# A change to a kernel

A Trainium2 kernel in raw Bass. Each change is traced through the code before it is run; then its result is given, and at the end why.

## The inputs

From the reference program:

~~~python
kernel_name = 'mk_flamingo_gated_d1_seqx_r2_308a24'
~~~

The reference program's inputs, by name, type and shape:

~~~text
x: float32 [4, 1024, 512]
ctx_768: float32 [4, 2048, 384]
g_xattn: float32 [1]
g_ffn: float32 [1]
L0_xattn_Wq: float32 [512, 512]
L0_xattn_bq: float32 [512]
L0_xattn_Wk: float32 [384, 512]
L0_xattn_bk: float32 [512]
L0_xattn_Wv: float32 [384, 512]
L0_xattn_bv: float32 [512]
L0_xattn_Wo: float32 [512, 512]
L0_xattn_bo: float32 [512]
L0_ffn_ln_gamma: float32 [512]
L0_ffn_ln_beta: float32 [512]
L0_ffn_fc1_q: int32 [512, 2048]
L0_ffn_fc1_scales: float32 [4, 2048]
L0_ffn_fc1_bias: float32 [2048]
L0_ffn_fc2_q: int32 [2048, 512]
L0_ffn_fc2_scales: float32 [16, 512]
L0_ffn_fc2_bias: float32 [512]
~~~

## The kernel

This version passes the check below. Parts that the changes do not touch are left out, as marked.

~~~python
from contextlib import ExitStack
import concourse.bass as bass
from concourse import mybir
ALU = mybir.AluOpType
ACT = mybir.ActivationFunctionType
AX_X = mybir.AxisListType.X
F32 = mybir.dt.float32
F32R = mybir.dt.float32r
I32 = mybir.dt.int32
P = 128
BANK = 512
HEADS = 16
D = 32
# ... lines 14 to 16 left out
def need(eng, sem, value):
    if isinstance(value, int) and value <= 0:
        return
    eng.wait_ge(sem, value)
# ... lines 21 to 23 left out
def at(base, slot, lag, unroll, total):
    item = unroll * base + (slot - lag)
    if isinstance(item, int) and not 0 <= item < total:
        return None
    return item
def run_steps(eng, step, total, unroll, first=1, last=0, tail=0):
    bodies = total // unroll
    for base in range(first):
        for slot in range(unroll):
            step(base, slot)
    with eng.Fori(first, bodies - last) as base:
        for slot in range(unroll):
            step(base, slot)
    for s in range((bodies - last) * unroll, total + tail):
        step(s // unroll, s % unroll)
# ... lines 39 to 41 left out
        self.ps = ctx.enter_context(nc.psum_tensor("ps", [P, 8, BANK], F32))
    def sb(self, ctx, name, shape, dt=F32):
        return ctx.enter_context(self.nc.sbuf_tensor(name, shape, dt))
    def sem(self, ctx, name):
        return ctx.enter_context(self.nc.semaphore(name))
# ... lines 47 to 54 left out
def project_queries(k, A, x, wq, bq, qT_d):
    nc, ps = k.nc, k.ps
    B, SQ, C = x.shape
    KT = C // P
    CH = B * SQ // BANK
    PER = SQ // BANK
    TT = BANK // P
    SCALE = float(D) ** -0.5
    x_rows = x.rearrange("b (t p) c -> (b t) p c", p=P)
    with ExitStack() as ctx:
        sb = lambda name, shape, dt=F32: k.sb(ctx, "pq_" + name, shape, dt)
        sem = lambda name: k.sem(ctx, "pq_" + name)
# ... lines 67 to 72 left out
        x_in = [sb(f"x_in{i}", [P, TT, C]) for i in range(2)]
# ... lines 74 to 91 left out
        norm_done = sem("norm_done")
# ... lines 93 to 191 left out
        def _(dve):
            def step(base, slot):
# ... lines 194 to 200 left out
                if (s := at(base, slot, 0, 2, CH)) is not None:
# ... lines 202 to 212 left out
                    for t in range(TT):
                        dve.tensor_scalar(x_in[slot][:, t, :], x_in[slot][:, t, :], meanvar[:, t, 0:1],
                                          rstd[:, t:t + 1], ALU.subtract, ALU.mult).then_inc(norm_done, 1)
                if (c := at(base, slot, 2, 2, CH)) is not None:
                    need(dve, q_stored[slot], 32 * base - 32)
                    for m in range(KT):
                        dve.wait_ge(qhi_done, KT * c + m + 1)
                        hi = q_hi[slot][:, m, :].bitcast(F32)
                        dve.scalar_tensor_tensor(q_lo[slot][:, m, :], ps[:, 4 + m, :], bias[:, m:m + 1], hi,
                                                 ALU.add, ALU.subtract).then_inc(qlo_done, 1)
                        need(dve, finite_done, KT * c + m)
                        dve.scalar_tensor_tensor(A["not_finite"][:, :], hi, 0.0, A["not_finite"][:, :], ALU.mult,
                                                 ALU.add).then_inc(finite_done, 1)
            dve.wait_ge(w_in, 32)
            dve.wait_ge(const, 6)
            dve.tensor_scalar(w[:, :, :], w[:, :, :], SCALE, None, ALU.mult).then_inc(setup, 1)
            dve.tensor_scalar(bias[:, :], bias_raw[:, :], SCALE, None, ALU.mult).then_inc(setup, 1)
# ... lines 230 to 234 left out
def project_keys_values(k, A, ctx_in, wk, bk, wv, bv, kT_d, v_d):
    nc, ps = k.nc, k.ps
    B, SK, CK = ctx_in.shape
    C = wk.shape[1]
    KT, MT = CK // P, C // P
    CH = B * SK // BANK
    PER = SK // BANK
    TT = BANK // P
    OUT = MT + TT
    rows = ctx_in.rearrange("b (t p) c -> (b t) p c", p=P)
    with ExitStack() as ctx:
        sb = lambda name, shape, dt=F32: k.sb(ctx, "kv_" + name, shape, dt)
        sem = lambda name: k.sem(ctx, "kv_" + name)
# ... lines 248 to 276 left out
        stored = [sem(f"stored{i}") for i in range(2)]
# ... lines 278 to 288 left out
        def _(sp):
            def step(base, slot):
# ... lines 291 to 295 left out
                if (c := at(base, slot, 1, PER, CH)) is not None:
# ... lines 297 to 300 left out
                    for part, kk in ((0, k_hi), (1, k_lo)):
                        dst = kT_d[part][bass.ds(C * batch, C), BANK * chunk:BANK * (chunk + 1)]
                        sp.dma_start(dst.rearrange("(m p) n -> p m n", p=P), kk[par][:, :, :].bitcast(F32)) \
                            .then_inc(stored[par], 16)
                    need(sp, v_done, TT * (c + 1))
                    dst = v_d[bass.ds(HEADS * batch, HEADS), :, TT * D * chunk:TT * D * (chunk + 1)]
                    sp.dma_start(dst.rearrange("h p n -> p h n"), v_out[par][:, :, :]).then_inc(stored[par], 16)
# ... lines 308 to 311 left out
            sp.dma_start(v_bias[:, :], bv.partition_broadcast(P)).then_inc(w_in, 16)
            run_steps(sp, step, CH, PER, first=1, tail=1)
            for i in range(2):
                sp.wait_ge(stored[i], 48 * (CH // 2))
# ... lines 316 to 355 left out
        def _(act):
            def step(base, slot):
                if (s := at(base, slot, 0, 2, CH)) is not None:
                    need(act, kv_done, OUT * (s - 1))
                    for kt in range(KT):
                        need(act, c_turned, KT * s + kt + 1)
                        act.activation(cT_hi[slot][:, kt, :], ps[:, kt, :], ACT.Identity).then_inc(chi_done, 1)
# ... lines 363 to 373 left out
        def _(dve):
            def step(base, slot):
# ... lines 376 to 381 left out
                if (c := at(base, slot, 1, 2, CH)) is not None:
                    par = (slot - 1) % 2
                    need(dve, stored[par], 48 * (base + (slot - 1) // 2))
                    for m in range(MT):
                        dve.wait_ge(khi_done, MT * c + m + 1)
                        hi = k_hi[par][:, m, :].bitcast(F32)
                        dve.scalar_tensor_tensor(k_lo[par][:, m, :], ps[:, 4 + m, :], k_bias[:, m:m + 1], hi,
                                                 ALU.add, ALU.subtract).then_inc(klo_done, 1)
                        need(dve, finite_done, MT * c + m)
                        dve.scalar_tensor_tensor(A["not_finite"][:, :], hi, 0.0, A["not_finite"][:, :], ALU.mult,
                                                 ALU.add).then_inc(finite_done, 1)
# ... lines 393 to 410 left out
            dve.tensor_reduce(ends[:, 3:4], A["not_finite"][:, :], AX_X, ALU.add).then_inc(path, 1)
# ... lines 412 to 418 left out
            dve.tensor_tensor(pick[:, 0:1], found[:, 0:1], found[:, 1:2], ALU.mult).then_inc(path, 1)
            dve.wait_ge(path, 7)
            dve.tensor_scalar(pick[:, 1:2], pick[:, 0:1], (0.99 * CLAMP / D) ** 2, None, ALU.is_gt).then_inc(path, 1)
            dve.tensor_scalar(pick[:, 2:3], found[:, 2:3], -CLAMP, CLAMP, ALU.mult, ALU.add).then_inc(path, 1)
            dve.wait_ge(path, 9)
            dve.tensor_tensor(A["clip_path"][:, :], pick[:, 1:2], found[:, 2:3], ALU.max).then_inc(path, 1)
            dve.wait_ge(path_pe, 2)
# ... lines 426 to 432 stand in the diff
    HALVES = SQ // BANK
    QT = BANK // P
    PER_HEAD = HALVES * QT
    UNROLL = 2 * PER_HEAD
# ... lines 437 to 444 stand in the diff
    assert SK == 4 * BANK and HALVES == 2 and KVT == 16
    def lagged(base, slot, lag):
        if at(base, slot, lag, UNROLL, STEPS) is None:
            return None, None
        return BODY * base + (slot - lag) // QT, (slot - lag) % QT
    def key_bank(lane, job):
        return 4 + (17 * lane + job) % 2
    with ExitStack() as ctx:
        sb = lambda name, shape, dt=F32: k.sb(ctx, "at_" + name, shape, dt)
        sem = lambda name: k.sem(ctx, "at_" + name)
        k_stack = [sb(f"k_stack{i}", [P, SK], F32R) for i in range(2)]
        q_stack = [sb(f"q_stack{i}", [P, SQ], F32R) for i in range(2)]
        v_head = [sb(f"v_head{i}", [P, KVT, D]) for i in range(2)]
        probT = [sb(f"probT{i}", [P, KVT, BANK]) for i in range(2)]
        gp_sum = [sb(f"gp_sum{i}", [P, 2, BANK]) for i in range(2)]
        total = sb("total", [P, 2, BANK])
        half_max = sb("half_max", [P, BODY * QT, 2])
# ... lines 462 to 469 stand in the diff
        clipped = sb("clipped", [P, 2 * BANK])
        wide = sb("wide", [P, 2, QT, P], F32R)
# ... lines 472 to 486 left out
        total_done = sem("total_done")
        pv_done = sem("pv_done")
# ... lines 489 to 496 stand in the diff
            with eng.If(clipping > 0):
                steps(eng, True)
            with eng.Else():
                steps(eng, False)
        @block.gpsimd
        def _(pool):
# ... lines 503 to 509 stand in the diff
                for i in range(1, GP_ADDS):
                    pool.wait_ge(exp_done, KVT * unit + 2 * i + 4)
                    pool.wait_ge(gp_added, GP_ADDS * unit + i)
                    pool.tensor_tensor(gp_sum[lane % 2][:, :, :], gp_sum[lane % 2][:, :, :],
                                       pairs[:, 2 * i + 2:2 * i + 4, :], ALU.add).then_inc(gp_added, 1)
            pool.memset(ones[:, :], 1.0).then_inc(const, 1)
# ... lines 516 to 518 left out
        def _(sp):
            def step(base, slot):
                if (n := at(base, slot, 0, 2, N_HEADS)) is not None:
                    need(sp, tile_done, HALVES * KVT * (n - 1))
                    r = bass.ds(D * n, D)
                    for g in range(3):
                        rows = slice(D * g, D * (g + 1))
                        sp.dma_start(q_stack[slot][rows, :].bitcast(F32), qT_d[g // 2][r, :]) \
                            .then_inc(qk_loaded[slot], 16)
                        sp.dma_start(k_stack[slot][rows, :].bitcast(F32), kT_d[g % 2][r, :]) \
                            .then_inc(qk_loaded[slot], 16)
# ... lines 530 to 536 stand in the diff
                rows = slice(P * (slot % PER_HEAD), P * (slot % PER_HEAD + 1))
                need(pe, max_done, 2 * (s - 1) + half + 1)
                for n in (2 * half, 2 * half + 1):
                    mm = pe.matmul(ps[:, n, :], q_stack[par][0:PARTS, rows],
                                   k_stack[par][0:PARTS, BANK * n:BANK * (n + 1)], start=True, stop=True)
                mm.then_inc(score_done, 1)
            def keys(base, slot, i):
                unit, r = lagged(base, slot, KEYS)
                if unit is None:
                    return
                lane = (slot - KEYS) // QT % BODY
                kv = 4 * r + i
                par, rows = lane // HALVES, PARTS if clipping else PARTS + 2
                if kv == 0:
                    pe.wait_ge(row_copied, unit + 1)
                if kv == KVT - 1:
                    if at(base, slot, KEYS - QT, UNROLL, STEPS) is not None:
                        pe.wait_ge(row_copied, unit + 2)
                else:
                    need(pe, exp_done, KVT * unit + kv - (0 if kv == ROW_AT else 1))
                q = BANK * (lane % HALVES)
                pe.matmul(ps[:, key_bank(lane, kv if kv < ROW_AT else kv + 1), :],
                          k_stack[par][0:rows, P * kv:P * (kv + 1)], q_stack[par][0:rows, q:q + BANK],
                          start=True, stop=True).then_inc(tile_done, 1)
            def turn_maxima(base, slot):
                if (slot - ROW) % QT or at(base, slot, ROW, UNROLL, STEPS) is None:
                    return
                unit, lane = BODY * base + (slot - ROW) // QT, (slot - ROW) // QT
                bank = key_bank(lane - 1, ROW_AT)
                pe.wait_ge(split_done, (5 if clipping else 3) * (unit + 1))
                need(pe, exp_done, KVT * (unit - 1) + ROW_AT - 1)
                for t in range(QT):
                    cols = slice(P * t, P * (t + 1))
                    if clipping:
                        for part in range(2):
                            mm = pe.matmul(ps[:, bank, cols], wide[:, part, t, :], ident_r[:, :],
                                           start=(part == 0), stop=(part == 1))
                    else:
                        mm = pe.matmul(ps[0:2, bank, cols], neg_hi[:, t, :], ident_r[:, :],
                                       start=True, stop=True)
                mm.then_inc(row_turned, 1)
            def values(base, slot):
# ... lines 579 to 583 left out
                pe.wait_ge(exp_done, KVT * unit + 4 * r + 4)
                if r == 0:
                    pe.wait_ge(v_loaded[head], 16 * (base if slot >= PV else base - 1) + 16)
                    need(pe, partial_done, unit)
                for g in range(4):
                    mm = pe.matmul(ps[D * g:D * (g + 1), 6, :], v_head[head][:, 4 * r + g, :],
                                   probT[lane % 2][:, 4 * r + g, :], start=(r == 0), stop=(r == QT - 1))
                if r == QT - 1:
                    mm.then_inc(pv_done, 1)
            def fold(base, slot):
                unit, r = lagged(base, slot, FOLD)
# ... lines 595 to 623 stand in the diff
            pe.wait_ge(const, 7)
            by_path(pe, pe_steps)
        def act_steps(act, clipping):
            def exps(base, slot, i):
                unit, r = lagged(base, slot, KEYS)
                if unit is None:
                    return
                lane = (slot - KEYS) // QT % BODY
                kv = 4 * r + i
# ... lines 633 to 639 stand in the diff
                else:
                    act.wait_ge(tile_done, KVT * unit + kv + 1)
                    src = ps[:, key_bank(lane, kv if kv < ROW_AT else kv + 1), :]
                act.activation(probT[lane % 2][:, kv, :], src, ACT.Exp).then_inc(exp_done, 1)
            def copy_maxima(base, slot):
                if (slot - ROW) % QT or at(base, slot, ROW, UNROLL, STEPS) is None:
# ... lines 646 to 649 left out
                if clipping:
                    need(act, shift_done, KVT * (unit - 1))
                    act.copy(neg_rows[lane % 2][:, :], ps[:, bank, :]).then_inc(row_copied, 1)
                else:
# ... lines 654 to 696 stand in the diff
                dst = half_max[:, slot, half:half + 1]
                src = ps[:, 2 * half:2 * half + 2, :].rearrange("p b n -> p (b n)")
                if clipping:
                    need(dve, max_done, 2 * s + half)
# ... lines 701 to 704 left out
            def split_maxima(base, slot):
                if (slot - ROW) % QT or at(base, slot, ROW, UNROLL, STEPS) is None:
                    return
                unit, first = BODY * base + (slot - ROW) // QT, (slot - ROW) % UNROLL
                n = 5 if clipping else 3
                pair = half_max[:, first:first + QT, :]
                dve.wait_ge(max_done, 2 * QT * (unit + 1))
# ... lines 712 to 719 left out
                dve.tensor_scalar(neg_hi[:, :, 0], row_max[:, :], -1.0, None, ALU.mult).then_inc(split_done, 1)
                dve.wait_ge(split_done, n * unit + 2)
                dve.scalar_tensor_tensor(neg_hi[:, :, 1], row_max[:, :], -1.0, neg_hi[:, :, 0].bitcast(F32),
                                         ALU.mult, ALU.subtract).then_inc(split_done, 1)
                if clipping:
                    dve.wait_ge(split_done, n * unit + 3)
                    for part in range(2):
                        dve.tensor_copy(wide[:, part, :, :], neg_hi[:, :, part:part + 1].bitcast(F32)
                                        .to_broadcast([P, QT, P])).then_inc(split_done, 1)
            def shift(base, slot, i):
# ... lines 730 to 741 left out
                dve.wait_ge(row_copied, unit + 1)
                dve.tensor_tensor(shifted[kv % 2][:, :], shifted[kv % 2][:, :], neg_rows[lane % 2][:, :],
                                  ALU.add).then_inc(shift_done, 1)
# ... lines 745 to 772 stand in the diff
                if s is not None:
                    maxima(slot, s, 0)
# ... lines 775 to 781 stand in the diff
                shift(base, slot, 3)
            run_steps(dve, step, STEPS, UNROLL, first=1, tail=GATHER)
        @block.vector
        def _(dve):
            dve.tensor_copy(ident_r[:, :], A["ident"][:, :]).then_inc(const, 1)
            dve.wait_ge(const, 3)
            for stack in k_stack:
                for n in range(SK // BANK // 2):
                    dve.tensor_copy(stack[PARTS:PARTS + 2, 2 * BANK * n:2 * BANK * (n + 1)].rearrange(
# ... lines 791 to 797 stand in the diff
    CH = B * SQ // BANK
    x_rows = x.rearrange("b (t p) c -> (b t) p c", p=P)
    PER = SQ // BANK
    with ExitStack() as ctx:
        sb = lambda name, shape, dt=F32: k.sb(ctx, "po_" + name, shape, dt)
        sem = lambda name: k.sem(ctx, "po_" + name)
        w_hi = sb("w_hi", [P, KT, C], F32R)
        w_lo = sb("w_lo", [P, KT, C], F32R)
# ... lines 806 to 822 stand in the diff
        tanh_done = sem("tanh_done")
        setup = sem("setup")
        passed = sem("passed")
        o_loaded = sem("o_loaded")
        x_loaded = [sem(f"x_loaded{i}") for i in range(2)]
        ohi_done = sem("ohi_done")
        olo_done = sem("olo_done")
        out_done = sem("out_done")
        biased = sem("biased")
# ... lines 832 to 835 left out
        x1_stored = [sem(f"x1_stored{i}") for i in range(2)]
        end = sem("end")
# ... lines 838 to 843 stand in the diff
        PIECES = flat[0][0].shape[1] // BANK
        PER_STEP = 2 * PIECES // CH
        assert flat[1][0].shape[1] // BANK == PIECES and PIECES == PER_STEP * CH // 2
        def piece(c, j):
            if isinstance(c, int) and c < CH // 2:
# ... lines 849 to 853 left out
        def _(pool):
            def step(base, slot):
                if (s := at(base, slot, 0, 2, CH)) is not None:
                    pool.wait_ge(x_loaded[slot], 16 * base + 16 + (16 if slot else 0))
                    pool.tensor_tensor(x_in[slot][:, :, :], x_in[slot][:, :, :],
                                       bias[:, :].unsqueeze(1).to_broadcast([P, TT, C]), ALU.add).then_inc(biased, 1)
            pool.wait_ge(setup, 3)
            run_steps(pool, step, CH, 2, first=1)
        @block.sync
# ... lines 863 to 872 stand in the diff
                    need(sp, stat_done, TT * (s - 1))
                    sp.dma_start(x_in[slot][:, :, :], x_rows[bass.ds(TT * s, TT)].rearrange("t p c -> p t c")) \
                        .then_inc(x_loaded[slot], 16)
                if (c := at(base, slot, 1, 2, CH)) is not None:
                    par = (slot - 1) % 2
# ... lines 878 to 887 stand in the diff
        @block.tensor
        def _(pe):
            def step(base, slot):
                if (c := at(base, slot, 1, 2, CH)) is not None:
                    par = (slot - 1) % 2
                    pe.wait_ge(ohi_done, KT * c + KT)
                    pe.wait_ge(olo_done, KT * c + KT)
                    for t in range(TT):
# ... lines 896 to 901 left out
                        mm.then_inc(out_done, 1)
            pe.wait_ge(setup, 2)
            run_steps(pe, step, CH, 2, first=2, tail=1)
        @block.scalar
        def _(act):
# ... lines 907 to 915 stand in the diff
                        wait_alone(act, weight_done, n + 1, passed)
                        act.activation(flat[layer][0][:, cols], weight[j % 2][:, :], ACT.Identity).then_inc(whi_done, 1)
            load_w2(act)
            act.wait_ge(w_in, 48)
            act.activation(tanhs[:, :], gates[:, :], ACT.Tanh).then_inc(tanh_done, 1)
            run_steps(act, step, CH, 2, first=2)
# ... lines 922 to 926 left out
        def _(dve):
            def split(s, j):
                layer, cols = piece(s, j)
# ... lines 930 to 932 left out
            def restore(s, j):
                layer, cols = piece(s, j)
                if isinstance(s, int) and s in (0, CH // 2) and j == 0:
                    dve.wait_ge((w1_loaded, w2_loaded)[layer], 32)
                if j == 0 and isinstance(s, int) is False:
                    dve.wait_ge(w2_loaded, 32)
                need(dve, wlo_done, PER_STEP * s + j - 1)
                dve.scalar_tensor_tensor(weight[j % 2][:, :], codes[layer][:, cols], -ZERO_POINT, scales[layer][:, cols],
                                         ALU.add, ALU.mult) \
                    .then_inc(weight_done, 1)
                if j > 0:
                    split(s, j - 1)
                if j == PER_STEP - 1:
# ... lines 946 to 955 stand in the diff
                        restore(s, j)
                if (c := at(base, slot, 1, 2, CH)) is not None:
                    par = (slot - 1) % 2
                    dve.wait_ge(biased, c + 1)
                    for t in range(TT):
                        dve.wait_ge(out_done, TT * c + t + 1)
                        dve.scalar_tensor_tensor(x_in[par][:, t, :], ps[:, 4 + t, :], tanhs[:, 0:1],
                                                 x_in[par][:, t, :], ALU.mult, ALU.add).then_inc(x1_done, 1)
                    need(dve, mv_done, TT * c)
                    for t in range(TT):
                        dve.wait_ge(x1_done, TT * c + t + 1)
                        dve.bn_stats(stats[:, t, :], x_in[par][:, t, :]).then_inc(stat_done, 1)
                    need(dve, kept, c)
                    for t in range(TT):
                        wait_alone(dve, stat_done, TT * c + t + 1, passed)
# ... lines 971 to 976 stand in the diff
            dve.tensor_tensor(w_lo[:, :, :], w_stage[:, :, :], w_hi[:, :, :].bitcast(F32), ALU.subtract) \
                .then_inc(setup, 1)
            dve.wait_ge(tanh_done, 1)
            dve.wait_ge(w_in, 48)
            dve.tensor_scalar(bias[:, :], bias[:, :], tanhs[:, 0:1], None, ALU.mult).then_inc(setup, 1)
# ... lines 982 to 988 left out
            dve.reciprocal(small[:, 2, :], small[:, 1, :]).then_inc(end, 1)
            dve.wait_ge(end, 4)
            dve.tensor_tensor(small[:, 3, :], small[:, 0, :], small[:, 2, :], ALU.mult).then_inc(root, 1)
            dve.wait_ge(root, 2)
            dve.tensor_tensor(small[:, 4, :], small[:, 3, :], small[:, 2, :], ALU.mult).then_inc(end, 1)
            dve.wait_ge(root, 3)
            dve.reciprocal(small[:, 5, :], A["root2"][:, :]).then_inc(end, 1)
            dve.wait_ge(end, 6)
            dve.tensor_tensor(A["norm12"][:, :], small[:, 2, :], small[:, 5, :], ALU.mult).then_inc(end, 1)
            dve.tensor_scalar(A["keep2"][:, :], A["root2"][:, :], tanhs[:, 1:2], None, ALU.mult).then_inc(end, 1)
            dve.tensor_scalar(A["half_gate"][:, :], tanhs[:, 1:2], 0.5, None, ALU.mult).then_inc(end, 1)
def feed_forward(k, A, x1_d, w1, w2, gamma, beta, b1, b2, out):
    nc, ps = k.nc, k.ps
    R, _, C = x1_d.shape
    KT, TT = C // P, BANK // P
    F = w1[0].shape[2]
    FT = F // P
    CH = R // TT
    UNROLL = 2 * FT
    STEPS = CH * FT
    LAG = 2
    out_rows = out.rearrange("b (t p) c -> (b t) p c", p=P)
    with ExitStack() as ctx:
        sb = lambda name, shape, dt=F32: k.sb(ctx, "ff_" + name, shape, dt)
        sem = lambda name: k.sem(ctx, "ff_" + name)
# ... lines 1014 to 1018 left out
        x_in = [sb(f"x_in{i}", [P, TT, C]) for i in range(2)]
# ... lines 1020 to 1044 left out
        out_done = sem("out_done")
        out_stored = [sem(f"out_stored{i}") for i in range(2)]
        block = ctx.enter_context(nc.Block())
        def next_chunk(base, slot, ahead=0):
# ... lines 1049 to 1051 left out
        def _(sp):
            def step(base, slot):
                c = 2 * base + slot
                sp.wait_ge(out_done, TT * c + TT)
# ... lines 1056 to 1067 left out
            sp.dma_start(b2_raw[:, :], b2.partition_broadcast(P)).then_inc(c_in, 16)
# ... lines 1069 to 1081 left out
        def _(pe):
            def step(base, slot):
# ... lines 1084 to 1097 left out
                if (e := at(base, slot, LAG, UNROLL, STEPS)) is not None:
# ... lines 1099 to 1101 left out
                    for t in range(TT):
                        if f == 0:
                            need(pe, out_done, TT * (chunk - 1) + t + 1)
                        cols = slice(P * t, P * (t + 1))
# ... lines 1106 to 1133 left out
        def _(pool):
            def step(base, slot):
                c = 2 * base + slot
                pool.wait_ge(kept_done, TT * c + TT)
                pool.tensor_tensor(x_in[slot][:, :, :], x_in[slot][:, :, :],
                                   b2_half[:, :].unsqueeze(1).to_broadcast([P, TT, C]), ALU.add).then_inc(base_done, 1)
# ... lines 1140 to 1142 left out
        def _(dve):
            def coefs(par, loads, c):
# ... lines 1145 to 1147 left out
                for i, src in enumerate(("mean1", "norm12", "keep2")):
                    dve.tensor_copy(coef[:, i, :], A[src][:, bass.ds(TT * c, TT)]).then_inc(coef_done, 1)
            def norm(par, c, t):
# ... lines 1151 to 1153 left out
                dve.tensor_scalar(normed[:, t, :], x_in[par][:, t, :], coef[:, 0, t:t + 1], coef[:, 1, t:t + 1],
                                  ALU.subtract, ALU.mult).then_inc(normed_done, 1)
                dve.wait_ge(normed_done, TT * c + t + 1)
                dve.scalar_tensor_tensor(x_in[par][:, t, :], normed[:, t, :], coef[:, 2, t:t + 1],
                                         x_in[par][:, t, :], ALU.mult, ALU.add).then_inc(kept_done, 1)
# ... lines 1159 to 1166 left out
            def step(base, slot):
# ... lines 1168 to 1184 left out
                if (slot - LAG) % FT == FT - 1 and at(base, slot, LAG, UNROLL, STEPS) is not None:
# ... lines 1186 to 1189 left out
                    for t in range(TT):
                        dve.scalar_tensor_tensor(x_in[par][:, t, :], ps[:, t, :], A["half_gate"][:, 0:1],
                                                 x_in[par][:, t, :], ALU.mult, ALU.add).then_inc(out_done, 1)
            dve.wait_ge(c_in, 64)
            dve.tensor_scalar(b2_half[:, :], b2_raw[:, :], A["half_gate"][:, 0:1], None, ALU.mult).then_inc(setup, 1)
# ... lines 1195 to 1203 left out
def loader(raw, codes, scales, loaded):
    def load(eng):
        eng.dma_start(raw[1][:, :, :], codes.rearrange("(k p) n -> p k n", p=P)).then_inc(loaded, 16)
        eng.dma_start(raw[0][:, :], scales.rearrange("k n -> (k n)").partition_broadcast(P)).then_inc(loaded, 16)
    return load
def gated_cross_attention_block(nc, x, ctx_768, g_xattn, g_ffn, wq, bq, wk, bk, wv, bv, wo, bo,
                                ln_gamma, ln_beta, fc1_q, fc1_scales, fc1_bias, fc2_q, fc2_scales, fc2_bias, out):
    B, SQ, C = x.shape
    SK = ctx_768.shape[1]
    F = fc1_q.shape[1]
    ROWS = B * SQ // P
    def dram(name, shape):
        return nc.dram_tensor(name, shape, F32, kind="Internal").ap()
    qT_d = [dram(f"qT_{part}", (B * C, SQ)) for part in ("hi", "lo")]
# ... lines 1218 to 1223 stand in the diff
        A = {name: k.sb(ctx, name, shape, dt) for name, shape, dt in (
            ("ident", [P, P], F32), ("fold", [P, D], F32), ("clip_path", [1, 1], I32), ("clip_high", [P, 1], F32),
            ("clip_low", [P, 1], F32), ("mean1", [P, ROWS], F32), ("root2", [P, ROWS], F32),
            ("norm12", [P, ROWS], F32), ("keep2", [P, ROWS], F32), ("half_gate", [P, 1], F32))}
        with ExitStack() as bounds:
            A |= {name: k.sb(bounds, name, [P, BANK]) for name in ("q_sq_sum", "k_sq_sum", "not_finite")}
            project_queries(k, A, x, wq, bq, qT_d)
# ... lines 1231 to 1239 stand in the diff
        'L0_xattn_Wv', 'L0_xattn_bv', 'L0_xattn_Wo', 'L0_xattn_bo', 'L0_ffn_ln_gamma', 'L0_ffn_ln_beta',
        'L0_ffn_fc1_q', 'L0_ffn_fc1_scales', 'L0_ffn_fc1_bias', 'L0_ffn_fc2_q', 'L0_ffn_fc2_scales',
        'L0_ffn_fc2_bias']
# ... lines 1243 to 1254 left out
    for i, (shape, dtype) in enumerate(_OUTS):
# ... lines 1256 to 1261 left out
~~~

## The check

Each version is built for the chip and then run in the instruction-level simulator with its race detector on. The run must end, and the outputs must be finite and agree with the reference within bounds. A version can fail by a data race, a semaphore race, a deadlock, NaN or inf, wrong values, a read of memory that it has not written, or a refusal by the build. The simulator fills memory that was never written with NaN and refuses most reads of bytes that still belong to an earlier tile.

## Change 1, to the kernel above

~~~diff
--- before.py
+++ after.py
@@ -426,7 +426,7 @@
             dve.tensor_copy(A["clip_high"][:, :], ps[:, 1, 0:1]).then_inc(path, 1)
             dve.wait_ge(path, 11)
             dve.tensor_scalar(A["clip_low"][:, :], A["clip_high"][:, :], -1.0, None, ALU.mult).then_inc(path, 1)
-def attend(k, A, shape, qT_d, kT_d, v_d, oT_d, load_w1):
+def attend(k, A, shape, qT_d, kT_d, v_d, oT_d, sum_d, load_w1):
     nc, ps = k.nc, k.ps
     B, SQ, SK = shape
     N_HEADS = B * HEADS
@@ -437,8 +437,7 @@
     BODY = UNROLL // QT
     STEPS = N_HEADS * PER_HEAD
     KVT = SK // P
-    ROW, KEYS, PV, PART, FOLD, GATHER = 4, 5, 6, 9, 12, 13
-    NORM_SLOT, STORE_SLOT = 10, 12
+    ROW, KEYS, PV, PART, FOLD, GATHER = 4, 5, 6, 9, 12, 14
     GP_ADDS = 5
     PARTS = 3 * D
     ROW_AT = KVT - 2
@@ -462,8 +461,7 @@
         row_max = sb("row_max", [P, QT])
         neg_hi = sb("neg_hi", [P, QT, 2], F32R)
         partial = sb("partial", [P, BANK])
-        gathered = [sb(name, [P, BANK]) for name in ("o_raw", "sum_a", "sum_b")]
-        o_out = sb("o_out", [P, BANK])
+        result = [sb(f"result{i}", [P, BANK]) for i in range(2)]
         ident_r = sb("ident_r", [P, P], F32R)
         ones = sb("ones", [P, D])
         ones_wide = sb("ones_wide", [P, BANK])
@@ -489,8 +487,7 @@
         partial_done = sem("partial_done")
         fold_done = sem("fold_done")
         gather_done = sem("gather_done")
-        norm_done = sem("norm_done")
-        o_stored = sem("o_stored")
+        stored = sem("stored")
         block = ctx.enter_context(nc.Block())
         def by_path(eng, steps):
             clipping = eng.value_load(A["clip_path"][0:1, 0:1], min_val=0, max_val=1)
@@ -503,7 +500,7 @@
             def step(base, lane):
                 unit = BODY * base + lane
                 pairs = probT[lane % 2]
-                need(pool, total_done, 2 * (unit - 1))
+                need(pool, fold_done, unit - 1)
                 pool.wait_ge(exp_done, KVT * unit + 4)
                 pool.tensor_tensor(gp_sum[lane % 2][:, :, :], pairs[:, 0:2, :], pairs[:, 2:4, :], ALU.add) \
                     .then_inc(gp_added, 1)
@@ -530,7 +527,16 @@
                     need(sp, pv_done, HALVES * (n - 1))
                     sp.dma_start(v_head[slot][:, :, :].rearrange("p t d -> p (t d)"),
                                  v_d[bass.ds(n, 1)].rearrange("h p n -> (h p) n")).then_inc(v_loaded[slot], 16)
-            run_steps(sp, step, N_HEADS, 2, first=2)
+                if (n := at(base, slot, 2, 2, N_HEADS)) is not None:
+                    for half in range(HALVES):
+                        sp.wait_ge(gather_done, HALVES * n + half + 1)
+                        cols = slice(BANK * half, BANK * (half + 1))
+                        sp.dma_start(oT_d[bass.ds(D * n, D), cols], result[half][0:D, :]).then_inc(stored, 16)
+                        for i in range(3):
+                            sp.dma_start(sum_d[i][bass.ds(n, 1), cols], result[half][D * (i + 1):D * (i + 1) + 1, :]) \
+                                .then_inc(stored, 16)
+            run_steps(sp, step, N_HEADS, 2, first=2, tail=2)
+            sp.wait_ge(stored, 64 * HALVES * N_HEADS)
         def pe_steps(pe, clipping):
             def scores(slot, s, half):
                 par = slot // PER_HEAD
@@ -595,29 +601,28 @@
                 if unit is None or r:
                     return
                 lane = (slot - FOLD) // QT % BODY
-                need(pe, gather_done, 3 * unit)
+                need(pe, gather_done, unit)
                 pe.wait_ge(partial_done, unit + 1)
                 pe.wait_ge(total_done, 2 * unit + 2)
-                for i, (a, b) in enumerate(((A["fold"], partial[:, :]), (ones, total[:, 0, :]),
-                                            (ones, total[:, 1, :]))):
-                    g = (lane + i) % 4
+                for g, (a, b) in enumerate(((A["fold"], partial[:, :]), (ones, total[:, 0, :]), (ones, total[:, 1, :]),
+                                            (ones, gp_sum[lane % 2][:, 1, :]))):
                     mm = pe.matmul(ps[D * g:D * (g + 1), 7, :], a[:, :], b, start=True, stop=True)
                 mm.then_inc(fold_done, 1)
             def step(base, slot):
                 s = at(base, slot, 0, UNROLL, STEPS)
+                keys(base, slot, 0)
                 if s is not None:
                     if slot % PER_HEAD == 0:
                         pe.wait_ge(qk_loaded[slot // PER_HEAD], 96 * base + 96)
                     scores(slot, s, 0)
-                keys(base, slot, 0)
+                keys(base, slot, 1)
                 values(base, slot)
-                keys(base, slot, 1)
+                turn_maxima(base, slot)
+                keys(base, slot, 2)
                 if s is not None:
                     scores(slot, s, 1)
-                turn_maxima(base, slot)
-                keys(base, slot, 2)
+                keys(base, slot, 3)
                 fold(base, slot)
-                keys(base, slot, 3)
             run_steps(pe, step, STEPS, UNROLL, first=1, tail=GATHER)
         @block.tensor
         def _(pe):
@@ -633,7 +638,7 @@
                 if kv == 0:
                     need(act, pv_done, unit - 1)
                     need(act, gp_added, GP_ADDS * (unit - 1))
-                    need(act, total_done, 2 * (unit - 1))
+                    need(act, total_done, 2 * (unit - 1) - 1)
                 if clipping:
                     act.wait_ge(shift_done, KVT * unit + kv + 1)
                     src = shifted[kv % 2][:, :]
@@ -654,43 +659,27 @@
                     q = BANK * (lane % HALVES)
                     act.activation(q_stack[lane // HALVES][PARTS:PARTS + 2, q:q + BANK],
                                    ps[0:2, bank, :], ACT.Identity).then_inc(row_copied, 1)
-            def gather(base, slot, i):
-                unit, r = lagged(base, slot, GATHER)
-                if unit is None or r:
-                    return
-                lane = (slot - GATHER) // QT % BODY
-                g = (lane + i) % 4
-                act.wait_ge(fold_done, unit + 1)
-                if lane == 0 and slot >= GATHER:
-                    need(act, norm_done, 3 * base)
-                act.copy(gathered[i][D * lane:D * (lane + 1), :], ps[D * g:D * (g + 1), 7, :]).then_inc(gather_done, 1)
             def step(base, slot):
                 exps(base, slot, 0)
-                gather(base, slot, 0)
                 exps(base, slot, 1)
-                gather(base, slot, 1)
                 if (slot - PART) % QT == 0 and at(base, slot, PART, UNROLL, STEPS) is not None:
                     unit = BODY * base + (slot - PART) // QT
                     act.wait_ge(pv_done, unit + 1)
                     need(act, fold_done, unit)
                     act.copy(partial[:, :], ps[:, 6, :]).then_inc(partial_done, 1)
                 copy_maxima(base, slot)
+                if (slot - GATHER) % QT == 0 and at(base, slot, GATHER, UNROLL, STEPS) is not None:
+                    unit, lane = BODY * base + (slot - GATHER) // QT, (slot - GATHER) // QT
+                    act.wait_ge(fold_done, unit + 1)
+                    need(act, stored, 64 * (unit - 1))
+                    act.copy(result[lane % 2][:, :], ps[:, 7, :]).then_inc(gather_done, 1)
                 exps(base, slot, 2)
-                gather(base, slot, 2)
                 exps(base, slot, 3)
-                if slot == STORE_SLOT and (not isinstance(base, int) or base > 0):
-                    act.wait_ge(norm_done, 3 * base)
-                    for lane in range(BODY):
-                        rows = bass.ds(2 * D * base - 2 * D + D * (lane // HALVES), D)
-                        half = BANK * (lane % HALVES)
-                        act.dma_start(oT_d[rows, half:half + BANK], o_out[D * lane:D * (lane + 1), :]) \
-                            .then_inc(o_stored, 16)
             run_steps(act, step, STEPS, UNROLL, first=1, tail=GATHER)
         @block.scalar
         def _(act):
             load_w1(act)
             by_path(act, act_steps)
-            act.wait_ge(o_stored, 16 * BODY * (STEPS // UNROLL))
         def dve_steps(dve, clipping):
             def maxima(slot, s, half):
                 dve.wait_ge(score_done, 2 * s + half + 1)
@@ -745,28 +734,17 @@
             def totals(base, slot):
                 if (slot - PART) % QT == 0 and at(base, slot, PART, UNROLL, STEPS) is not None:
                     unit, lane = BODY * base + (slot - PART) // QT, (slot - PART) // QT
-                    pairs = probT[lane % 2]
+                    last = probT[lane % 2][:, KVT - 4:KVT, :]
                     dve.wait_ge(exp_done, KVT * unit + KVT)
                     need(dve, fold_done, unit)
-                    dve.tensor_tensor(total[:, :, :], pairs[:, KVT - 4:KVT - 2, :], pairs[:, KVT - 2:KVT, :],
-                                      ALU.add).then_inc(total_done, 1)
+                    dve.tensor_tensor(total[:, :, :], last[:, 0:2, :], last[:, 2:4, :], ALU.add) \
+                        .then_inc(total_done, 1)
                 if (slot - FOLD + 1) % QT == 0 and at(base, slot, FOLD - 1, UNROLL, STEPS) is not None:
                     unit, lane = BODY * base + (slot - FOLD + 1) // QT, (slot - FOLD + 1) // QT
                     dve.wait_ge(gp_added, GP_ADDS * unit + GP_ADDS)
                     dve.wait_ge(total_done, 2 * unit + 1)
-                    dve.tensor_tensor(total[:, :, :], total[:, :, :], gp_sum[lane % 2][:, :, :], ALU.add) \
+                    dve.tensor_tensor(total[:, 0, :], total[:, 0, :], gp_sum[lane % 2][:, 0, :], ALU.add) \
                         .then_inc(total_done, 1)
-            def normalise(base, slot):
-                if slot != NORM_SLOT or (isinstance(base, int) and base == 0):
-                    return
-                o_raw, sum_a, sum_b = gathered
-                dve.wait_ge(gather_done, 3 * BODY * base)
-                dve.tensor_tensor(sum_a[:, :], sum_a[:, :], sum_b[:, :], ALU.add).then_inc(norm_done, 1)
-                dve.wait_ge(norm_done, 3 * base - 2)
-                dve.reciprocal(sum_a[:, :], sum_a[:, :]).then_inc(norm_done, 1)
-                dve.wait_ge(norm_done, 3 * base - 1)
-                need(dve, o_stored, 16 * BODY * (base - 1))
-                dve.tensor_tensor(o_out[:, :], o_raw[:, :], sum_a[:, :], ALU.mult).then_inc(norm_done, 1)
             def step(base, slot):
                 s = at(base, slot, 0, UNROLL, STEPS)
                 split_maxima(base, slot)
@@ -775,7 +753,6 @@
                 shift(base, slot, 0)
                 shift(base, slot, 1)
                 totals(base, slot)
-                normalise(base, slot)
                 if s is not None:
                     maxima(slot, s, 1)
                 shift(base, slot, 2)
@@ -791,7 +768,7 @@
                         "p (a n) -> p a n", a=2), ones_wide[PARTS:PARTS + 2, :].unsqueeze(1)
                         .to_broadcast([2, 2, BANK])).then_inc(const, 1)
             by_path(dve, dve_steps)
-def project_out(k, A, x, oT_d, wo, bo, g_attn, g_ffn, x1_d, raws, weights, load_w2, w1_loaded, w2_loaded):
+def project_out(k, A, x, oT_d, sum_d, inv_d, wo, bo, g_attn, g_ffn, x1_d, raws, weights, load_w2, w1_loaded, w2_loaded):
     nc, ps = k.nc, k.ps
     B, SQ, C = x.shape
     KT, TT = C // P, BANK // P
@@ -806,17 +783,22 @@
         gates = sb("gates", [P, 2])
         tanhs = sb("tanhs", [P, 2])
         bias = sb("bias", [P, C])
-        oT_in = sb("oT_in", [P, KT, BANK])
+        with ExitStack() as first:
+            oT_in = [k.sb(first, f"po_oT_in{i}", [P, KT, BANK]) for i in range(2)]
+        oT_lo = [sb(f"oT_lo{i}", [P, KT, BANK], F32R) for i in range(2)]
+        inverse = sb("inverse", [P, KT, BANK])
         x_in = [sb(f"x_in{i}", [P, TT, C]) for i in range(2)]
         weight = [sb(f"weight{i}", [P, BANK]) for i in range(2)]
         oT_hi = [sb(f"oT_hi{i}", [P, KT, BANK], F32R) for i in range(2)]
-        oT_lo = [sb(f"oT_lo{i}", [P, KT, BANK], F32R) for i in range(2)]
         eps = sb("eps", [P, 1])
         stats = sb("stats", [P, TT, 6])
         meanvar = sb("meanvar", [P, TT, 2])
         mv_all = sb("mv_all", [P, CH * TT, 2])
         small = weight[0][:, 0:6 * CH * TT].rearrange("p (i n) -> p i n", i=6)
         w_in = sem("w_in")
+        sums_in = sem("sums_in")
+        inverted = sem("inverted")
+        div_done = sem("div_done")
         weight_done = sem("weight_done")
         whi_done = sem("whi_done")
         wlo_done = sem("wlo_done")
@@ -838,6 +820,8 @@
         root = sem("root")
         block = ctx.enter_context(nc.Block())
         w_stage = x_in[1]
+        sums = x_in[0]
+        assert B * HEADS * SQ == P * BANK and C == BANK
         flat = [[w[part][:, :, :].rearrange("p k n -> p (k n)") for part in range(2)] for w in weights]
         scales = [raw[0] for raw in raws]
         codes = [raw[1][:, :, :].rearrange("p k n -> p (k n)") for raw in raws]
@@ -863,10 +847,14 @@
         def _(sp):
             def step(base, slot):
                 if (s := at(base, slot, 0, 2, CH)) is not None:
-                    need(sp, ohi_done, KT * s)
-                    need(sp, olo_done, KT * s)
-                    sp.dma_start(oT_in[:, :, :], oT_d[bass.ds(C * base, C), BANK * slot:BANK * (slot + 1)]
+                    need(sp, out_done, TT * (s - 1))
+                    sp.dma_start(oT_in[slot][:, :, :], oT_d[bass.ds(C * base, C), BANK * slot:BANK * (slot + 1)]
                                  .rearrange("(k p) n -> p k n", p=P)).then_inc(o_loaded, 16)
+                    need(sp, div_done, KT * s)
+                    for g in range(P // D):
+                        heads = inv_d[bass.ds(HEADS * base, HEADS), BANK * slot:BANK * (slot + 1)]
+                        sp.dma_start(inverse[D * g:D * (g + 1), :, :], heads.rearrange("(k g) n -> g k n", g=P // D)[g]
+                                     .partition_broadcast(D)).then_inc(o_loaded, 16)
                     if slot == 1:
                         need(sp, setup, 3)
                     need(sp, x1_stored[slot], 16 * base)
@@ -878,10 +866,15 @@
                     sp.wait_ge(x1_done, TT * c + TT)
                     sp.dma_start(x1_d[bass.ds(TT * c, TT)].rearrange("t p c -> p t c"), x_in[par][:, :, :]) \
                         .then_inc(x1_stored[par], 16)
+            for i in range(3):
+                sp.dma_start(sums[:, i, :], sum_d[i].rearrange("h (a n) -> (h a) n", n=BANK)).then_inc(sums_in, 16)
             sp.dma_start(w_stage[:, :, :], wo.rearrange("(k p) n -> p k n", p=P)).then_inc(x_loaded[1], 16)
             sp.dma_start(gates[:, 0:1], g_attn.partition_broadcast(P)).then_inc(w_in, 16)
             sp.dma_start(gates[:, 1:2], g_ffn.partition_broadcast(P)).then_inc(w_in, 16)
             sp.dma_start(bias[:, :], bo.partition_broadcast(P)).then_inc(w_in, 16)
+            sp.wait_ge(inverted, 3)
+            sp.dma_start(inv_d.rearrange("h (a n) -> (h a) n", n=BANK), sums[:, 0, :]).then_inc(sums_in, 16)
+            sp.wait_ge(sums_in, 64)
             run_steps(sp, step, CH, 2, first=1, tail=1)
             for i in range(2):
                 sp.wait_ge(x1_stored[i], 16 * (CH // 2))
@@ -907,9 +900,9 @@
             def step(base, slot):
                 if (s := at(base, slot, 0, 2, CH)) is not None:
                     need(act, out_done, TT * (s - 1))
-                    act.wait_ge(o_loaded, 16 * s + 16)
                     for kt in range(KT):
-                        act.activation(oT_hi[slot][:, kt, :], oT_in[:, kt, :], ACT.Identity).then_inc(ohi_done, 1)
+                        act.wait_ge(div_done, KT * s + kt + 1)
+                        act.activation(oT_hi[slot][:, kt, :], oT_in[slot][:, kt, :], ACT.Identity).then_inc(ohi_done, 1)
                     for j in range(PER_STEP):
                         n = PER_STEP * s + j
                         layer, cols = piece(s, j)
@@ -946,10 +939,13 @@
                     split(s, j)
             def step(base, slot):
                 if (s := at(base, slot, 0, 2, CH)) is not None:
-                    need(dve, out_done, TT * (s - 1))
+                    dve.wait_ge(o_loaded, 80 * s + 80)
+                    for kt in range(KT):
+                        dve.tensor_tensor(oT_in[slot][:, kt, :], oT_in[slot][:, kt, :], inverse[:, kt, :],
+                                          ALU.mult).then_inc(div_done, 1)
                     for kt in range(KT):
                         dve.wait_ge(ohi_done, KT * s + kt + 1)
-                        dve.tensor_tensor(oT_lo[slot][:, kt, :], oT_in[:, kt, :], oT_hi[slot][:, kt, :].bitcast(F32),
+                        dve.tensor_tensor(oT_lo[slot][:, kt, :], oT_in[slot][:, kt, :], oT_hi[slot][:, kt, :].bitcast(F32),
                                           ALU.subtract).then_inc(olo_done, 1)
                 if (s := at(base, slot, 0, 2, CH)) is not None:
                     for j in range(PER_STEP):
@@ -971,6 +967,12 @@
                         dve.bn_aggr(meanvar[:, t, :], stats[:, t, :]).then_inc(mv_done, 1)
                     dve.wait_ge(mv_done, TT * c + TT)
                     dve.tensor_copy(mv_all[:, bass.ds(TT * c, TT), :], meanvar[:, :, :]).then_inc(kept, 1)
+            dve.wait_ge(sums_in, 48)
+            dve.tensor_tensor(sums[:, 0, :], sums[:, 0, :], sums[:, 1, :], ALU.add).then_inc(inverted, 1)
+            dve.wait_ge(inverted, 1)
+            dve.tensor_tensor(sums[:, 0, :], sums[:, 0, :], sums[:, 2, :], ALU.add).then_inc(inverted, 1)
+            dve.wait_ge(inverted, 2)
+            dve.reciprocal(sums[:, 0, :], sums[:, 0, :]).then_inc(inverted, 1)
             dve.wait_ge(x_loaded[1], 16)
             dve.tensor_copy(w_hi[:, :, :], w_stage[:, :, :]).then_inc(setup, 1)
             dve.wait_ge(setup, 1)
@@ -1218,6 +1220,8 @@
     kT_d = [dram(f"kT_{part}", (B * C, SK)) for part in ("hi", "lo")]
     v_d = dram("v_heads", (B * HEADS, P, SK // P * D))
     oT_d = dram("oT", (B * C, SQ))
+    sum_d = [dram(f"sums{i}", (B * HEADS, SQ)) for i in range(3)]
+    inv_d = dram("inverse_sums", (B * HEADS, SQ))
     x1_d = dram("x1", (ROWS, P, C))
     with ExitStack() as ctx:
         k = Core(nc, ctx)
@@ -1231,9 +1235,9 @@
             project_keys_values(k, A, ctx_768, wk, bk, wv, bv, kT_d, v_d)
         w1_raw, w1 = weight_space(k, ctx, "w1", C // P, F)
         w1_loaded, w2_loaded = k.sem(ctx, "w1_loaded"), k.sem(ctx, "w2_loaded")
-        attend(k, A, (B, SQ, SK), qT_d, kT_d, v_d, oT_d, loader(w1_raw, fc1_q, fc1_scales, w1_loaded))
+        attend(k, A, (B, SQ, SK), qT_d, kT_d, v_d, oT_d, sum_d, loader(w1_raw, fc1_q, fc1_scales, w1_loaded))
         w2_raw, w2 = weight_space(k, ctx, "w2", F // P, C)
-        project_out(k, A, x, oT_d, wo, bo, g_xattn, g_ffn, x1_d, (w1_raw, w2_raw), (w1, w2),
+        project_out(k, A, x, oT_d, sum_d, inv_d, wo, bo, g_xattn, g_ffn, x1_d, (w1_raw, w2_raw), (w1, w2),
                     loader(w2_raw, fc2_q, fc2_scales, w2_loaded), w1_loaded, w2_loaded)
         feed_forward(k, A, x1_d, w1, w2, ln_gamma, ln_beta, fc1_bias, fc2_bias, out)
 _INS = ['x', 'ctx_768', 'g_xattn', 'g_ffn', 'L0_xattn_Wq', 'L0_xattn_bq', 'L0_xattn_Wk', 'L0_xattn_bk',
~~~

### Trace

1. The diff, in order.
- `attend` gains `sum_d`; `GATHER` 13 → 14; NORM and STORE slots go. `gathered`/`o_out` become `result[2]`; `norm_done`/`o_stored` become one `stored`.
- Pool: `gp_sum` reuse waits `fold_done`. SP: four stores per unit, all on `stored`.
- PE: four folds in bank 7, step order changed. ACT: `total_done` wait lowered by one, one bank-7 copy. DVE: `totals` halved, `normalise` removed.
- `project_out`: `oT_in` pair in a closed ExitStack, then `oT_lo`; `inverse`, `sums = x_in[0]`; semaphores `sums_in`, `inverted`, `div_done`; five DMAs per chunk on `o_loaded`.
- Callers: DRAM `sum_d`, `inv_d`.

2. Pool's `gp_sum`. `need(pool, fold_done, unit - 1)` at unit 2 waits for 1, so unit 0's fold has read `gp_sum[0]`. Unit 9 waits for 8, covering unit 7. The fold reads `gp_sum[lane % 2][:, 1, :]` after `total_done >= 2*unit + 2`. The second total waits for all five `gp_added` of that unit, so the operand is complete before PE reads it.

3. ACT's `probT` reuse. Unit u writes the buffer of u-2. The first total of u-2 gives count 2(u-2)+1 = 2u-3, and the new wait is 2(u-1)-1 = 2u-3. The second total does not need `probT`. At u=2 the wait is 1; u=1 skips. The lowered number matches its reader.

4. Fold and bank 7. Unit u's fold waits `gather_done >= u`, now one increment per unit, so the copy of u-1 has finished. The four outputs start at partitions 0, 32, 64, 96 and cover all 128 rows read by `act.copy`. The copy waits `fold_done >= u + 1`. `total` is rewritten only after `fold_done >= unit`. No bank conflict appears here.

5. PE order. Does moving `turn_maxima` and `keys` create a cycle? Key 15 of unit u runs at slot offset 8 as call i=3 and needs `row_copied >= u + 2`; the turn for u+1 is at the same slot, between calls 1 and 2, ahead of it. It waits `exp_done >= 16u + 13`, met by key 12, call 0 of that step. The cycle does not form.

6. SP progress. Iteration i loads head i, then waits for gathers of head i-2, whose last unit 2i-3 is copied at slot 4(2i-3)+14 = 8i+2. Head i+1 is first needed at 8i+8. The last gather is at STEPS-4+14 = STEPS+10, inside tail 14. No deadlock.

7. `result` and `stored`. At negative lag, slot 2 gives lane -3, parity 1, and unit 4*base-3 is odd: the right buffer. SP stores 4 DMAs, 64 counts, per unit. ACT has `need(act, stored, 64 * (unit - 1))`.
- Unit 0: skipped; copies `result[0]`, `gather_done` = 1. SP issues four stores.
- Unit 1: value 0, skipped; copies `result[1]`, `gather_done` = 2. SP passes `wait_ge(gather_done, 2)` and issues four more, with no wait on the first four.
- Unit 2: waits for 64, then overwrites `result[0]`.

Can the 64 come from somewhere other than unit 0's stores? Eight DMAs are in flight on one semaphore. For instance three stores of unit 0 (48) plus one of unit 1 (16) reach 64 while the 32-row store of `result[0]` still reads. The Trainium skill's DMA page says completion is not FIFO per issuing engine, and that two DMAs in flight sharing one semaphore can satisfy a wait before the earlier has landed. Nothing in SP's printed lines between the halves waits on `stored`. At unit 9 the threshold is 512, and stores of units 7 and 8 can be in flight the same way. The ambiguous wait stands, and recurs on nearly every unit.

8. `o_loaded`. Chunk s adds 16 + 4*16 = 80 and DVE waits `80 * s + 80`. SP at chunk 0 issues all five, then the `x_in[0]` load. At slot 1, `need(sp, out_done, TT * 0)` is skipped and `oT_in[1]` is issued at once, adding 16 to `o_loaded`. So DVE's wait for 80 can be met by four of chunk 0's loads and chunk 1's first. The `need(sp, div_done, KT * s)` stands after that load, not before it. Formerly `ohi_done` and `olo_done` preceded each load, which kept one load outstanding. A second wait has the same fault.

9. `oT_in` aliasing. The inner ExitStack closes before `oT_lo` is allocated with the same shape, so both pairs appear intended for the same bytes. DVE multiplies in place, ACT waits `div_done` to read, and DVE writes lo after `ohi_done`. A reload of the slot waits `out_done >= TT*(s-1)`, after PE has used chunk s-2. If the addresses coincide, the order holds; the allocator's lines are not printed.

10. `sums`. Three loads give `sums_in` 48, awaited before the adds; the three steps are chained by `inverted`, the store starts at 3, and SP waits 64 before `x_in[0]` is reloaded. The fourth DMA cannot start before 48 was consumed, so this semaphore is clean. `attend` ends with `wait_ge(stored, 64 * HALVES * N_HEADS)`, which covers the DRAM handoff. The DMAs into `inverse` take partition groups of 32 through dim 0, which is legal.

11. Weighing. Steps 7 and 8 each show a wait that different increments can meet. Step 7 comes first in the run, at unit 2, and follows from the printed program on every schedule as a missing order. The same gap would expose `result` to an overwrite during a store, but its root is the shared semaphore count. The forecast is a semaphore race at `stored`.

Verdict before the run: it fails with a semaphore race (chance of passing: 5 in 100).

### Result

The version failed with a semaphore race.

~~~text
SemaphoreRace: Activation (I-6304) waits for semaphore $161 at_stored >= 64, which can be met by SP (I-3147) (incremented it to 16), SP (I-3148) (incremented it to 32), SP (I-3149) (incremented it to 48), SP (I-3150) (incremented it to 64) and also by SP (I-3152) (incremented it to 80), SP (I-3153) (incremented it to 96), SP (I-3154) (incremented it to 112), SP (I-3155) (incremented it to 128): on hardware the wait may pass after either.
~~~

## Trying a fix

Step 7 already names this fault. The Activation wait for `at_stored >= 64` is unit 2's; SP's increments to 64 are unit 0's four stores and those to 128 unit 1's. Each `result` buffer needs its own semaphore. Step 8's shared `o_loaded` is the same slip, mended by splitting it per `oT_in` slot and giving `inverse` its own.

~~~diff
--- before.py
+++ after.py
@@ -488,5 +488,5 @@
         fold_done = sem("fold_done")
         gather_done = sem("gather_done")
-        stored = sem("stored")
+        stored = [sem(f"stored{i}") for i in range(2)]
         block = ctx.enter_context(nc.Block())
         def by_path(eng, steps):
@@ -532,10 +532,11 @@
                         sp.wait_ge(gather_done, HALVES * n + half + 1)
                         cols = slice(BANK * half, BANK * (half + 1))
-                        sp.dma_start(oT_d[bass.ds(D * n, D), cols], result[half][0:D, :]).then_inc(stored, 16)
+                        sp.dma_start(oT_d[bass.ds(D * n, D), cols], result[half][0:D, :]).then_inc(stored[half], 16)
                         for i in range(3):
                             sp.dma_start(sum_d[i][bass.ds(n, 1), cols], result[half][D * (i + 1):D * (i + 1) + 1, :]) \
-                                .then_inc(stored, 16)
+                                .then_inc(stored[half], 16)
             run_steps(sp, step, N_HEADS, 2, first=2, tail=2)
-            sp.wait_ge(stored, 64 * HALVES * N_HEADS)
+            for half in range(HALVES):
+                sp.wait_ge(stored[half], 64 * N_HEADS)
         def pe_steps(pe, clipping):
             def scores(slot, s, half):
@@ -672,5 +673,5 @@
                     unit, lane = BODY * base + (slot - GATHER) // QT, (slot - GATHER) // QT
                     act.wait_ge(fold_done, unit + 1)
-                    need(act, stored, 64 * (unit - 1))
+                    need(act, stored[lane % 2], 64 * (BODY // 2 * base + lane // 2))
                     act.copy(result[lane % 2][:, :], ps[:, 7, :]).then_inc(gather_done, 1)
                 exps(base, slot, 2)
@@ -806,5 +807,6 @@
         setup = sem("setup")
         passed = sem("passed")
-        o_loaded = sem("o_loaded")
+        o_loaded = [sem(f"o_loaded{i}") for i in range(2)]
+        inverse_loaded = sem("inverse_loaded")
         x_loaded = [sem(f"x_loaded{i}") for i in range(2)]
         ohi_done = sem("ohi_done")
@@ -850,10 +852,10 @@
                     need(sp, out_done, TT * (s - 1))
                     sp.dma_start(oT_in[slot][:, :, :], oT_d[bass.ds(C * base, C), BANK * slot:BANK * (slot + 1)]
-                                 .rearrange("(k p) n -> p k n", p=P)).then_inc(o_loaded, 16)
+                                 .rearrange("(k p) n -> p k n", p=P)).then_inc(o_loaded[slot], 16)
                     need(sp, div_done, KT * s)
                     for g in range(P // D):
                         heads = inv_d[bass.ds(HEADS * base, HEADS), BANK * slot:BANK * (slot + 1)]
                         sp.dma_start(inverse[D * g:D * (g + 1), :, :], heads.rearrange("(k g) n -> g k n", g=P // D)[g]
-                                     .partition_broadcast(D)).then_inc(o_loaded, 16)
+                                     .partition_broadcast(D)).then_inc(inverse_loaded, 16)
                     if slot == 1:
                         need(sp, setup, 3)
@@ -940,5 +942,6 @@
             def step(base, slot):
                 if (s := at(base, slot, 0, 2, CH)) is not None:
-                    dve.wait_ge(o_loaded, 80 * s + 80)
+                    dve.wait_ge(o_loaded[slot], 16 * base + 16)
+                    dve.wait_ge(inverse_loaded, 64 * s + 64)
                     for kt in range(KT):
                         dve.tensor_tensor(oT_in[slot][:, kt, :], oT_in[slot][:, kt, :], inverse[:, kt, :],
~~~

Unit u waits for 64 * (u // 2) on its own buffer's semaphore, and that buffer's next four stores follow u's `gather_done`. A slot's next `oT_in` load follows `out_done`, and the next four `inverse` loads follow `div_done`, so both new counts are closed. Three more semaphores are taken. The aliasing of `oT_in` and `oT_lo`, SBUF space and any use of `o_loaded` on left-out lines remain the risks; a pass is more likely than not. Chance of passing: 83 in 100.

The patched version passed the check.

The pass bears out the per-buffer counts for `result`; the patched version was not run on a chip. It cures the fault and keeps the alternating buffers and the early `oT_in` load, giving up three semaphores and no overlap. The `o_loaded` split went in with it: no run reported that fault, and none tested the split alone. The pass meets the forecast's risks of aliasing and space as far as the check reaches.

## Why change 1 failed

A wait for a count identifies its DMAs only if any further increment is ordered after the wait, or after the increments that it counted. The Trainium skill's DMA page asks for one semaphore per in-flight slot. Before the change, `o_stored` carried one batch at a time: the DVE waited for the earlier stores before it wrote `o_out` again, and the next batch followed `norm_done`.

On a chip the stored data could be wrong: `act.copy` could overwrite `result[0]` while a store still reads it.

The trace in hindsight. Step 7 decided it, with the right lines and batches.
- Step 7 has a slip: "Unit 1: value 0, skipped". Unit 1's copy is at base 1, slot 2, inside `Fori`, where `base` is presumably not a Python int, so a wait for 0 is emitted and passes at once. The finding is untouched.
- Step 1 says "`totals` halved". The first total still adds both halves; only the second is cut to half 0.

Step 8's second fault is sound by the code, but no run reported it; the patched version removes it together with the first. Step 9 rests on the unprinted allocator. The pass of the patched version supports the aliasing order and the absence of deadlock in steps 5 and 6, in the simulator only.

To carry over. When successive batches of DMAs share a completion semaphore, check that each increment of the later batch is ordered after the wait on the earlier batch, or after the increments which that wait counts. If neither holds, a wait for the earlier batch's total does not identify that batch.
